# Adaptive layernorm block with channel attention and gated channel-mix feed-forward

A Trainium2 kernel in raw Bass, and a series of changes to it. Each change is traced through the code, then its result is given.

The kernel walks over batch rows `b`, each cut into four chunks of 512 tokens, and overlaps the attention preparation of row `b + 1` with the output and feed-forward steps of row `b`. The sync queue moves rows and chunks, Pool builds constants, computes reciprocal standard deviations and issues accumulating DMAs, the Scalar engine evacuates PSUM and applies activations, the Vector engine takes statistics, normalises, mixes and gates, and the Tensor engine does transposes and matmuls. Many per-chunk buffers have two slots chosen by `j % 2`, while `x_in`, `x2`, `z_t`, `st_a` and `ag_a` have one slot per chunk. Ordering between engines, and between dependent instructions on one engine, is by explicit semaphores, and the counts of many of them grow with the chunk index `i = CH * b + j`.

## The inputs

The reference program's inputs, by name, type and shape:

~~~text
L0_attn_x: float32 [8, 2048, 256]
L0_attn_w_qkv: float32 [256, 1536]
L0_attn_b_qkv: float32 [1536]
L0_attn_w_fc: float32 [512, 256]
L0_attn_b_fc: float32 [256]
L0_attn_gamma: float32 [256]
L0_attn_beta: float32 [256]
L0_ffn_W_r: float32 [256, 256]
L0_ffn_W_k: float32 [256, 256]
L0_ffn_W_v: float32 [256, 256]
L0_ffn_mu_r: float32 [256]
L0_ffn_mu_k: float32 [256]
L0_c: float32 [8, 256]
L0_wmod: float32 [256, 1536]
~~~

## The kernel

This version passes the check below. Parts that the changes do not touch are left out, as marked.

~~~python
from contextlib import ExitStack
import concourse.bass as bass
from concourse import mybir
F32 = mybir.dt.float32
F32R = mybir.dt.float32r
ALU = mybir.AluOpType
ACT = mybir.ActivationFunctionType
AX = mybir.AxisListType.X
P = 128
def adaln_block(nc, x, w_qkv, b_qkv, w_fc, b_fc, gamma, beta, w_r, w_k, w_v, mu_r, mu_k, c, wmod, out):
    B, L, D = x.shape
    HD = w_fc.shape[0]
    DX = 64
    H = HD // DX
    KD = D // P
    NP = H // 2
    CT = 512
    CH = L // CT
    NT = CT // P
    LAST = D - 1
    QK = 2 * HD
    SM_SCALE = float(DX) ** -0.5
    EPS_LN, EPS_ATT = 1e-5, 1e-6
    assert (KD, NP, NT, CH) == (2, 4, 4, 4)
    x_v = x.rearrange("b (j t p) d -> b j p t d", p=P, t=NT)
    out_v = out.rearrange("b (j t p) d -> b j p t d", p=P, t=NT)
    with ExitStack() as ctx:
        def sb(name, shape):
            return ctx.enter_context(nc.sbuf_tensor(name, shape, F32))
        def part(name, shape):
            return ctx.enter_context(nc.sbuf_tensor(name, shape, F32R))
        def bank(name):
            return ctx.enter_context(nc.psum_tensor(name, [P, 512], F32))
        def sem(name):
            return ctx.enter_context(nc.semaphore(name))
        gram = bank("gram")
        tr = [bank(f"tr{h}") for h in range(KD)]
        att = [bank(f"att{q}") for q in range(2)]
        work = [bank(f"work{w}") for w in range(3)]
        def r_banks(alone):
            return (att[0], att[1]) if alone else (work[2], work[0])
        def k_banks(alone):
            return (gram, work[2]) if alone else (work[1], work[2])
        def att_banks(j, alone):
            return tr if alone and j == 1 else att
        ident = sb("ident", [P, P])
        ident_c = sb("ident_c", [P, KD, D])
        last_c = sb("last_c", [P, D])
        neg_half, half, quarter, minus_one, eps_att = (
            sb(n, [P, NT]) for n in ("neg_half", "half", "quarter", "minus_one", "eps_att"))
        wqkv_sb = sb("wqkv_sb", [P, KD, 3 * HD])
        wqk_last = sb("wqk_last", [P, QK])
        bv_col = sb("bv_col", [P, NP])
        wfc_c = sb("wfc_c", [P, NP, D])
        w_r_t = sb("w_r_t", [P, KD, D])
        w_k_t = sb("w_k_t", [P, KD, D])
        w_v_t = sb("w_v_t", [P, KD, D])
        mu_col = sb("mu_col", [P, 2, KD])
        wv_t = sb("wv_t", [P, NP, D])
        th_c = sb("th_c", [P, KD * B])
        silu_u = sb("silu_u", [P, KD * B])
        silu = sb("silu", [P, KD * B])
        mod_col = sb("mod_col", [P, 8, B])
        vb_col = sb("vb_col", [P, NP, B])
        col8 = sb("col8", [B, 2])
        fc_mean = sb("fc_mean", [P, NP])
        scratch = nc.dram_tensor("row_scratch", [B, 5 * D + QK], F32)
        rows = sb("rows", [P, 4, D])
# ... lines 69 to 80 left out
        s_dif = sb("s_dif", [P, NP, DX])
        s_exp = sb("s_exp", [P, NP, DX])
        s_sum = sb("s_sum", [P, NP])
        s_inv = sb("s_inv", [P, NP])
        attn = sb("attn", [P, NP, P])
        m_sb = sb("m_sb", [P, KD, D])
        x_in = sb("x_in", [P, CH, NT, D])
        z = sb("z", [P, 2, NT, D])
        z_t = sb("z_t", [P, CH, KD, CT])
        st_a = sb("st_a", [P, CH, NT, 6])
        ag_a = sb("ag_a", [P, CH, 8, NT])
        ssq = sb("ssq", [P, 2, NT])
        sq = sb("sq", [P, NT, D])
        ve_o = sb("ve_o", [P, 2, NT])
        rs_o = sb("rs_o", [P, 2, NT])
        t_buf = sb("t_buf", [P, NT, D])
        x2 = sb("x2", [P, CH, NT, D])
        st_2 = sb("st_2", [P, 2, NT, 6])
        ag_2 = sb("ag_2", [P, 2, 8, NT])
        z2 = sb("z2", [P, NT, D])
        h2t = sb("h2t", [P, KD, 1 + L])
        mx = sb("mx", [P, 2, 2, KD, CT])
        xr, xk = mx[:, 0], mx[:, 1]
        k_hi, k_lo = (part(n, [P, 2, KD, CT]) for n in ("k_hi", "k_lo"))
        y = sb("y", [P, 2, NT, D])
        dif = t_buf[:].rearrange("p t d -> p (t d)").rearrange("p (k n) -> p k n", k=KD)
        pv_t = gq[:].rearrange("p m (n d) -> p (m n) d", d=D)
        def y_buf(j, alone):
            return x_in[:, j] if alone else y[:, j % 2]
        def k_split(j):
            return k_hi[:, j % 2], k_lo[:, j % 2]
        def o_banks(j, alone):
            return att if alone and j == CH - 1 else work[0:2]
        def mixed(j, alone):
            return (z_t[:, 2 * j - CH], z_t[:, 2 * j - CH + 1]) if alone and j >= CH // 2 else (xr[:, j % 2], xk[:, j % 2])
        wmod_sb = h2t[:, :, 1:1 + 6 * D]
        w_ffn = y[:].rearrange("p s t d -> p (s t d)")[:, 0:3 * KD * D].rearrange(
            "p (n k d) -> p n k d", n=3, k=KD)
        NR = 5 * D + QK
        CB, CA, QB, GB = 0, D, 2 * D, 2 * D + QK
        room8 = mx[0:B].rearrange("p m s k n -> p (m s k n)")
        row8 = room8[:, 0:NR]
        tmp8 = room8[:, NR:NR + 4 * D].rearrange("p (n d) -> p n d", n=4)
        bqk8 = z2[0:B].rearrange("p t d -> p (t d)")
        c_sb, gamma8, beta8, bfc8 = (t_buf[0:B, n] for n in range(4))
        ident_ready = sem("ident_ready")
        const_ready = sem("const_ready")
        pool_step = sem("pool_step")
        c_loaded = sem("c_loaded")
# ... lines 130 to 182 left out
        m_ready = sem("m_ready")
        x_loaded = [sem(f"x_loaded{j}") for j in range(CH)]
        st_a_done = sem("st_a_done")
        ag_a_step = sem("ag_a_step")
        rs_a_ready = sem("rs_a_ready")
        z_ready = sem("z_ready")
        z_turned = sem("z_turned")
        z_used = sem("z_used")
        z_t_ready = sem("z_t_ready")
        x2_rowed = [sem(f"x2_rowed{j}") for j in range(CH)]
        x2_filled = [sem(f"x2_filled{j}") for j in range(CH)]
        att_done = sem("att_done")
        ssq_ready = sem("ssq_ready")
        ve_o_done = sem("ve_o_done")
        rs_o_ready = sem("rs_o_ready")
        t_done = sem("t_done")
        x2_ready = sem("x2_ready")
        st_2_done = sem("st_2_done")
        ag_2_step = sem("ag_2_step")
        rs_2_step = sem("rs_2_step")
        rs_2_ready = sem("rs_2_ready")
        z2_ready = sem("z2_ready")
        z2_turned = sem("z2_turned")
        h2_ready = sem("h2_ready")
        dif_done = sem("dif_done")
        xk_mixed = sem("xk_mixed")
        xr_mixed = sem("xr_mixed")
        k_done = sem("k_done")
        k_pos_ready = sem("k_pos_ready")
        k_sq_ready = sem("k_sq_ready")
        k_hi_ready = sem("k_hi_ready")
        k_lo_ready = sem("k_lo_ready")
        r_done = sem("r_done")
        th_ready = sem("th_ready")
        o_done = sem("o_done")
        ro_ready = sem("ro_ready")
        x2_stored = [sem(f"x2_stored{j}") for j in range(CH)]
        y_end_stored = sem("y_end_stored")
        y_end_ready = sem("y_end_ready")
        y_stored = [sem(f"y_stored{s}") for s in range(2)]
        def wait_past(eng, semaphore, count):
            if not isinstance(count, int) or count > 0:
                eng.wait_ge(semaphore, count)
        block = ctx.enter_context(nc.Block())
        @block.sync
        def _(sp):
            def load_x(b, j):
                sp.dma_start(x_in[:, j], x_v[b, j]).then_inc(x_loaded[j], 16)
            def load_ca_row(b):
                src = scratch[b, CA:CA + D].partition_broadcast(P)
                sp.dma_start(rows[:, 3], src).then_inc(ca_loaded, 16)
            def load_edges(b):
                sp.dma_start(wqk_aug[P - 1:P, KD - 1, :], scratch[b, QB:QB + QK].unsqueeze(0)).then_inc(edge_loaded, 16)
                sp.dma_start(res[P - 1:P, KD - 1, :], scratch[b, CB:CB + D].unsqueeze(0)).then_inc(edge_loaded, 16)
            def load_gates(b):
                src = scratch[b, GB:GB + 2 * D].partition_broadcast(P)
                sp.dma_start(rows[:, 0:2].rearrange("p r d -> p (r d)"), src).then_inc(gates_loaded, 16)
            def load_gb(b):
                src = scratch[b, GB + 2 * D:NR].partition_broadcast(P)
                sp.dma_start(rows[:, 2], src).then_inc(gb_loaded, 16)
            def next_x(b, j):
                sp.wait_ge(z_ready, CH * (b - 1) + j + 1)
                load_x(b, j)
            def next_ca(b):
                sp.wait_ge(m_ready, b)
                sp.wait_ge(wv_ready, b)
                load_ca_row(b)
                load_edges(b)
            def next_gates(b):
                for j in range(CH):
                    sp.wait_ge(x2_rowed[j], 16 * b)
                sp.wait_ge(now_step, 3 * b - 2)
                load_gates(b)
            def next_gb(b):
                sp.wait_ge(now_ready, b)
                load_gb(b)
            def store_x2(b, j):
                sp.wait_ge(x2_ready, CH * b + j + 1)
                sp.dma_start(out_v[b, j], x2[:, j]).then_inc(x2_stored[j], 16)
            def row_x2(b, j):
                sp.dma_start(x2[:, j], rows[:, 1].unsqueeze(1).to_broadcast([P, NT, D])).then_inc(x2_rowed[j], 16)
            def renew_x2(b, j):
                sp.wait_ge(gates_loaded, 16 * (b + 1))
                sp.wait_ge(x2_stored[j], 16 * b)
                sp.wait_ge(z2_ready, CH * (b - 1) + j + 1)
                row_x2(b, j)
            def row_steps(b, far):
                next_gates(b + 1)
                if far:
                    next_x(b + 2, 0)
                    next_x(b + 2, 1)
                store_x2(b, 0)
                renew_x2(b + 1, 0)
                if far:
                    next_x(b + 2, 2)
                store_x2(b, 1)
                renew_x2(b + 1, 1)
                next_gb(b + 1)
                if far:
                    next_x(b + 2, 3)
                store_x2(b, 2)
                renew_x2(b + 1, 2)
                store_x2(b, 3)
                renew_x2(b + 1, 3)
                if far:
                    next_ca(b + 2)
# ... lines 289 to 322 left out
            for q in range(2):
                half = slice(2 * q, 2 * q + 2)
                sp.wait_ge(y_end_ready, q + 1)
                sp.dma_start(out_v[B - 1, CH - 1, :, half], y_buf(CH - 1, True)[:, half]).then_inc(y_end_stored, 16)
            sp.wait_ge(y_stored[0], 16 * B * CH // 2)
            sp.wait_ge(y_stored[1], 16 * (B * CH // 2 - 1))
            sp.wait_ge(y_end_stored, 32)
        @block.gpsimd
        def _(pool):
            def build_constants():
                nc.gpsimd.memset(ident[:], 0.0).then_inc(pool_step, 1)
                nc.gpsimd.memset(ident_c[:], -1.0 / D).then_inc(pool_step, 1)
                nc.gpsimd.memset(last_c[:], -1.0 / D).then_inc(pool_step, 1)
                pool.wait_ge(pool_step, 3)
                nc.gpsimd.affine_select(out=ident[:], in_=ident[:], compare_op=ALU.not_equal, fill=1.0, base=0,
                                        pattern=[[-1, P]], channel_multiplier=1).then_inc(ident_ready, 1)
                nc.gpsimd.affine_select(out=ident_c[:], in_=ident_c[:], compare_op=ALU.not_equal, fill=1.0 - 1.0 / D,
                                        base=0, pattern=[[P, KD], [-1, D]], channel_multiplier=1).then_inc(const_ready, 1)
                nc.gpsimd.memset(last_c[:, LAST:D], 1.0 - 1.0 / D).then_inc(const_ready, 1)
                nc.gpsimd.memset(half[:], 0.5).then_inc(const_ready, 1)
                nc.gpsimd.memset(minus_one[:], -1.0).then_inc(const_ready, 1)
                nc.gpsimd.memset(quarter[:], 0.25).then_inc(const_ready, 1)
                nc.gpsimd.memset(eps_att[:], EPS_ATT).then_inc(const_ready, 1)
                nc.gpsimd.memset(neg_half[:], -0.5).then_inc(const_ready, 1)
                nc.gpsimd.memset(attn[:], 0.0).then_inc(const_ready, 1)
                nc.gpsimd.memset(h2t[:, :, 0:1], 0.0).then_inc(const_ready, 1)
                nc.gpsimd.memset(z[:, :, :, LAST:D], 1.0).then_inc(const_ready, 1)
                pool.wait_ge(const_ready, 10)
            def layernorm_factors(i, st, ag, st_done, ag_step, ready, eps):
                pool.wait_ge(st_done, i + 1)
                nc.gpsimd.tensor_tensor(ag[:, 0], st[:, :, 1], st[:, :, 4], ALU.add)
                nc.gpsimd.tensor_tensor(ag[:, 1], st[:, :, 1], st[:, :, 4], ALU.subtract)
                nc.gpsimd.tensor_tensor(ag[:, 2], st[:, :, 2], st[:, :, 5], ALU.add).then_inc(ag_step, 1)
                pool.wait_ge(ag_step, 4 * i + 1)
                nc.gpsimd.tensor_tensor(ag[:, 3], ag[:, 0], half[:], ALU.mult)
                nc.gpsimd.tensor_tensor(ag[:, 4], ag[:, 1], ag[:, 1], ALU.mult)
                nc.gpsimd.tensor_scalar(ag[:, 5], ag[:, 2], 1.0 / D, eps, ALU.mult, ALU.add).then_inc(ag_step, 1)
                pool.wait_ge(ag_step, 4 * i + 2)
                nc.gpsimd.tensor_tensor(ag[:, 4], ag[:, 4], quarter[:], ALU.mult).then_inc(ag_step, 1)
                pool.wait_ge(ag_step, 4 * i + 3)
                nc.gpsimd.tensor_tensor(ag[:, 6], ag[:, 4], ag[:, 5], ALU.add).then_inc(ag_step, 1)
                pool.wait_ge(ag_step, 4 * i + 4)
                nc.gpsimd.tensor_tensor(ag[:, 7], ag[:, 6], neg_half[:], ALU.pow).then_inc(ready, 1)
            def rstd_a(b, j):
                layernorm_factors(CH * b + j, st_a[:, j], ag_a[:, j], st_a_done, ag_a_step, rs_a_ready, EPS_LN)
            def rstd_2(b, j):
                i, ag = CH * b + j, ag_2[:, j % 2]
                layernorm_factors(i, st_2[:, j % 2], ag, st_2_done, ag_2_step, rs_2_step, EPS_LN)
                nc.gpsimd.tensor_tensor(ag[:, 0], ag[:, 3], minus_one[:], ALU.mult).then_inc(rs_2_step, 1)
                pool.wait_ge(rs_2_step, 2 * i + 2)
                nc.gpsimd.tensor_tensor(ag[:, 1], ag[:, 0], ag[:, 7], ALU.mult).then_inc(rs_2_ready, 1)
            def rstd_o(b, j):
                i, s = CH * b + j, j % 2
                pool.wait_ge(ssq_ready, i + 1)
                nc.gpsimd.tensor_tensor(ve_o[:, s], ssq[:, s], eps_att[:], ALU.add).then_inc(ve_o_done, 1)
                pool.wait_ge(ve_o_done, i + 1)
                nc.gpsimd.tensor_tensor(rs_o[:, s], ve_o[:, s], neg_half[:], ALU.pow).then_inc(rs_o_ready, 1)
            def fill_x2(b, j):
                pool.wait_ge(x2_rowed[j], 16 * (b + 1))
                nc.gpsimd.dma_start(x2[:, j], x_v[b, j], accum_op=ALU.add).then_inc(x2_filled[j], 16)
            def prep_wv(b):
                centre_wv(b)
                bias_wv(b)
            def centre_wv(b):
                pool.wait_ge(ca_loaded, 16 * (b + 1))
                wait_past(pool, m_ready, b)
                nc.gpsimd.tensor_tensor(wv_aug[:], wv_t[:], rows[:, 3].unsqueeze(1).to_broadcast([P, NP, D]),
                                        ALU.mult).then_inc(wv_step, 1)
                pool.wait_ge(wv_step, 2 * b + 1)
                nc.gpsimd.tensor_tensor(wv_aug[:, :, 0:LAST], wv_aug[:, :, 0:LAST],
                                        wv_aug[:, :, LAST:D].to_broadcast([P, NP, LAST]), ALU.subtract).then_inc(wv_step, 1)
            def bias_wv(b):
                pool.wait_ge(wv_step, 2 * b + 2)
                pool.wait_ge(vb_ready, 1)
                nc.gpsimd.tensor_copy(wv_aug[:, :, LAST], vb_col[:, :, b]).then_inc(wv_ready, 1)
            def add_y(b, j, alone=False):
                i = CH * b + j
                pool.wait_ge(ro_ready, 2 * i + 2)
                pool.wait_ge(x2_stored[j], 16 * (b + 1))
                nc.gpsimd.dma_start(out_v[b, j], y_buf(j, alone), accum_op=ALU.add).then_inc(y_stored[j % 2], 16)
            def row_steps(b, first, far):
                n = b + 1
                rstd_o(b, 0)
                if not first:
                    add_y(b - 1, 2)
                    fill_x2(b, 2)
                rstd_2(b, 0)
                if first:
                    rstd_o(b, 1)
                    rstd_a(n, 2)
                    rstd_2(b, 1)
                    rstd_o(b, 2)
                    rstd_a(n, 3)
                else:
                    prep_wv(n)
                    rstd_o(b, 1)
                    rstd_2(b, 1)
                    rstd_o(b, 2)
                    add_y(b - 1, 3)
                    fill_x2(b, 3)
                rstd_2(b, 2)
                rstd_o(b, 3)
                if first:
                    prep_wv(n)
                add_y(b, 0)
                fill_x2(n, 0)
                rstd_2(b, 3)
                if far:
                    rstd_a(n + 1, 0)
                    rstd_a(n + 1, 1)
                add_y(b, 1)
                fill_x2(n, 1)
                if far:
                    rstd_a(n + 1, 2)
                    rstd_a(n + 1, 3)
# ... lines 438 to 454 left out
            for j in range(CH):
                rstd_a(0, j)
            pool.wait_ge(w_copied, 2)
            pool.wait_ge(row8_b_ready, 1)
            centre_wv(0)
            rstd_a(1, 0)
# ... lines 461 to 470 left out
        def _(act):
            def load_weights():
                act.dma_start(bqk8, b_qkv[0:QK].partition_broadcast(B)).then_inc(bias_loaded, 16)
                act.dma_start(bfc8, b_fc.partition_broadcast(B)).then_inc(bias_loaded, 16)
# ... lines 475 to 486 left out
            def tanh_c():
                act.wait_ge(c_turned, 1)
                nc.scalar.activation(th_c[:], work[0][:, 0:KD * B], ACT.Tanh, scale=0.5).then_inc(c_tanh, 1)
            def copy_weights(first, dsts):
                for n, (dst, src) in enumerate(dsts):
                    act.wait_ge(w_turned, first + n + 1)
                    nc.scalar.activation(dst.rearrange("p a d -> p (a d)"), src[:], ACT.Copy).then_inc(w_copied, 1)
            def copy_z_t(b, j):
                i = CH * b + j
                for h in range(KD):
                    act.wait_ge(z_turned, 2 * i + h + 1)
                    nc.scalar.activation(z_t[:, j, h], tr[h][:], ACT.Copy).then_inc(z_t_ready, 1)
            def copy_gram(b):
                act.wait_ge(z_used, CH * (b + 1))
                nc.scalar.activation(g_sb[:, 0], gram[:, 0:D], ACT.Copy)
                nc.scalar.activation(g_sb[:, 1, P:D], gram[:, D:D + P], ACT.Copy).then_inc(g_up_ready, 1)
            def copy_gram_low(b):
                act.wait_ge(gram_turned, b + 1)
                nc.scalar.activation(g_sb[:, 1, 0:P], gram[:, D + P:2 * D], ACT.Copy).then_inc(g_ready, 1)
            def copy_gq(b):
                for m in range(KD):
                    act.wait_ge(gq_done, 2 * b + m + 1)
                    nc.scalar.activation(gq[:, m], att[m][:], ACT.Copy).then_inc(gq_ready, 1)
            def exps(b):
                act.wait_ge(s_dif_ready, b + 1)
                nc.scalar.activation(s_exp[:], s_dif[:], ACT.Exp, scale=SM_SCALE).then_inc(exp_done, 1)
            def copy_pv(b):
                for g in range(2):
# ... lines 515 to 517 left out
            def squares(b, j, alone=False):
                i, s = CH * b + j, j % 2
                wait_past(act, ssq_ready, i)
                for t in range(NT):
                    if t % 2 == 0:
                        act.wait_ge(att_done, 2 * i + t // 2 + 1)
                    ins = nc.scalar.activation(sq[:, t], att_banks(j, alone)[t // 2][:, (t % 2) * D:(t % 2 + 1) * D], ACT.Square,
                                               scale=float(D) ** -0.5, accum_out=ssq[:, s, t:t + 1])
                ins.then_inc(ssq_ready, 1)
            def copy_h2(b, j):
                i = CH * b + j
                for h in range(KD):
                    act.wait_ge(z2_turned, 2 * i + h + 1)
                    nc.scalar.activation(h2t[:, h, 1 + j * CT:1 + (j + 1) * CT], tr[h][:], ACT.Identity,
                                         bias=mod_now[:, h:h + 1], scale=mod_now[:, 2 + h:3 + h]).then_inc(h2_ready, 1)
            def take_r(b, j, alone=False):
                i, y_j = CH * b + j, y_buf(j, alone)
                if not alone:
                    wait_past(act, y_stored[j % 2], 16 * (2 * b + j // 2))
                for q in range(2):
                    act.wait_ge(r_done, 2 * i + q + 1)
                    nc.scalar.activation(y_j[:, 2 * q:2 * q + 2].rearrange("p t d -> p (t d)"), r_banks(alone)[q][:],
                                         ACT.Tanh, scale=0.5).then_inc(th_ready, 1)
            def take_k(b, j, alone=False, halves=(0, 1)):
                i = CH * b + j
                for h in halves:
                    k = k_banks(alone)[h]
                    act.wait_ge(k_done, 2 * i + h + 1)
                    nc.scalar.activation(k[:], k[:], ACT.Relu).then_inc(k_pos_ready, 1)
                    act.wait_ge(k_pos_ready, 2 * i + h + 1)
                    nc.scalar.activation(k[:], k[:], ACT.Square).then_inc(k_sq_ready, 1)
                    act.wait_ge(k_sq_ready, 2 * i + h + 1)
                    nc.scalar.activation(k_split(j)[0][:, h], k[:], ACT.Copy).then_inc(k_hi_ready, 1)
            def prep_base_qk(b):
                act.wait_ge(prep_step, 2 * b + 2)
                for k in range(KD):
                    n = P if k < KD - 1 else P - 1
                    nc.scalar.activation(wqk_aug[0:n, k], wqk_last[0:n], ACT.Copy, scale=neg_d[0:n])
                    ins = nc.scalar.activation(res[0:n, k], ident_c[0:n, k], ACT.Copy, scale=d_now[0:n, k:k + 1])
                ins.then_inc(prep_base, 1)
            def make_z2(b, j):
                i, s = CH * b + j, j % 2
                act.wait_ge(rs_2_ready, i + 1)
                for t in range(NT):
                    ins = nc.scalar.activation(z2[:, t], x2[:, j, t], ACT.Identity, bias=ag_2[:, s, 1, t:t + 1],
                                               scale=ag_2[:, s, 7, t:t + 1])
                ins.then_inc(z2_ready, 1)
            def row_steps(b, first):
                n = b + 1
                squares(b, 0)
                copy_z_t(n, 0)
                prep_base_qk(n)
                if first:
                    squares(b, 1)
                    copy_z_t(n, 1)
                    make_z2(b, 0)
                else:
                    take_r(b - 1, 3)
                    take_k(b - 1, 3)
                    make_z2(b, 0)
                    squares(b, 1)
                    copy_z_t(n, 1)
                copy_h2(b, 0)
                squares(b, 2)
                copy_z_t(n, 2)
                take_r(b, 0)
                make_z2(b, 1)
                take_k(b, 0)
                copy_h2(b, 1)
                squares(b, 3)
                make_z2(b, 2)
                copy_z_t(n, 3)
                copy_gram(n)
                copy_gram_low(n)
                copy_h2(b, 2)
                take_r(b, 1)
                take_k(b, 1)
                copy_gq(n)
                make_z2(b, 3)
                exps(n)
                take_r(b, 2)
                take_k(b, 2, halves=(0,))
                copy_pv(n)
                take_k(b, 2, halves=(1,))
                copy_h2(b, 3)
# ... lines 603 to 647 left out
        def _(dve):
            def make_silu():
                dve.wait_ge(c_tanh, 1)
                nc.vector.scalar_tensor_tensor(silu_u[:], th_c[:], 1.0, work[0][:, 0:KD * B], ALU.add,
                                               ALU.mult).then_inc(row8_step, 1)
                dve.wait_ge(row8_step, 1)
                nc.vector.tensor_scalar(silu[:], silu_u[:], 0.5, None, ALU.mult).then_inc(silu_ready, 1)
            def take_mod_col(half, done, bank):
                dve.wait_ge(done, 1)
                flat = mod_col[:].rearrange("p m b -> p (m b)")
                w = KD * B
                for m, add in ((2 * half, 0.0), (2 * half + 1, 1.0)):
                    ins = nc.vector.tensor_scalar(flat[:, m * w:(m + 1) * w], bank[:, m * w:(m + 1) * w], add, None, ALU.add)
                ins.then_inc(mod_col_ready, 1)
            def rows_a():
                centred = row8[:, CB:CB + D]
                dve.wait_ge(rows_a_done, 1)
                dve.wait_ge(bias_loaded, 16 * 2)
                nc.vector.tensor_scalar(row8[:, CA:CA + D], work[0][0:B, D:2 * D], 1.0, None, ALU.add)
                nc.vector.scalar_tensor_tensor(centred, work[0][0:B, 0:D], 0.0, bfc8, ALU.add, ALU.add,
                                               accum_out=col8[:, 0:1]).then_inc(row8_a_read, 1)
                dve.wait_ge(row8_a_read, 1)
                nc.vector.tensor_scalar(col8[:, 1:2], col8[:, 0:1], 1.0 / D, None, ALU.mult).then_inc(row8_step, 1)
                dve.wait_ge(row8_step, 2)
                nc.vector.tensor_scalar(centred, centred, col8[:, 1:2], None,
                                        ALU.subtract).then_inc(row8_ca_ready, 1)
# ... lines 674 to 685 left out
            def rows_b():
# ... lines 687 to 689 left out
                for n in range(2):
                    src, size, sign = work[0][0:B, n * D:(n + 1) * D], tmp8[:, 2 * n], tmp8[:, 2 * n + 1]
                    nc.vector.tensor_scalar(sign, src, -1.0, None, ALU.mult).then_inc(row8_step, 1)
                    dve.wait_ge(row8_step, steps + 1)
                    nc.vector.tensor_tensor(size, sign, src, ALU.max).then_inc(row8_step, 1)
                    dve.wait_ge(row8_step, steps + 2)
                    nc.vector.tensor_scalar(sign, src, 0.0, 2.0, ALU.is_ge, ALU.mult).then_inc(row8_step, 1)
                    nc.vector.tensor_scalar(size, size, 0.25, None, ALU.max).then_inc(row8_step, 1)
                    dve.wait_ge(row8_step, steps + 4)
                    nc.vector.scalar_tensor_tensor(size, sign, -1.0, size, ALU.add, ALU.mult).then_inc(row8_step, 1)
                    dve.wait_ge(row8_step, steps + 5)
                    steps += 5
                nc.vector.tensor_tensor(row8[:, GB:GB + D], tmp8[:, 0], gamma8, ALU.mult)
                nc.vector.tensor_tensor(row8[:, GB + D:GB + 2 * D], tmp8[:, 0], beta8, ALU.mult)
                nc.vector.tensor_scalar(row8[:, GB + 2 * D:NR], tmp8[:, 2], 0.5, None, ALU.mult).then_inc(row8_b_ready, 1)
            def centre_fc():
                dve.wait_ge(wfc_loaded, 16)
                nc.vector.tensor_reduce(fc_mean[:], wfc_c[:], AX, ALU.add).then_inc(fc_step, 1)
                dve.wait_ge(fc_step, 1)
                nc.vector.tensor_scalar(fc_mean[:], fc_mean[:], 1.0 / D, None, ALU.mult).then_inc(fc_step, 1)
                dve.wait_ge(fc_step, 2)
                for p in range(NP):
                    ins = nc.vector.tensor_scalar(wfc_c[:, p], wfc_c[:, p], fc_mean[:, p:p + 1], None, ALU.subtract)
                ins.then_inc(fc_ready, 1)
            def stats_a(b, j):
                i = CH * b + j
                dve.wait_ge(x_loaded[j], 16 * (b + 1))
                for t in range(NT):
                    ins = nc.vector.bn_stats(st_a[:, j, t], x_in[:, j, t])
                ins.then_inc(st_a_done, 1)
            def make_z(b, j, first=False):
                i = CH * b + j
                dve.wait_ge(rs_a_ready, i + 1)
                if not (first and j < 2):
                    dve.wait_ge(z_used, i - 1)
                for t in range(NT):
                    ins = nc.vector.tensor_scalar(z[:, j % 2, t, 0:LAST], x_in[:, j, t, 0:LAST], ag_a[:, j, 3, t:t + 1],
                                                  ag_a[:, j, 7, t:t + 1], ALU.subtract, ALU.mult)
                ins.then_inc(z_ready, 1)
            def make_x2(b, j, mixes=None, alone=False):
                i, s = CH * b + j, j % 2
                wait_past(dve, xk_mixed, CH * b + (max(j - 1, 0) if mixes is None else mixes))
                dve.wait_ge(rs_o_ready, i + 1)
                for t in range(NT):
                    ins = nc.vector.scalar_tensor_tensor(t_buf[:, t], att_banks(j, alone)[t // 2][:, (t % 2) * D:(t % 2 + 1) * D],
                                                         rs_o[:, s, t:t + 1], g_row[:], ALU.mult, ALU.mult)
                ins.then_inc(t_done, 1)
                dve.wait_ge(t_done, i + 1)
                dve.wait_ge(x2_filled[j], 16 * (b + 1))
                nc.vector.tensor_tensor(x2[:, j], t_buf[:], x2[:, j], ALU.add).then_inc(x2_ready, 1)
            def stats_2(b, j):
                i, s = CH * b + j, j % 2
                dve.wait_ge(x2_ready, i + 1)
                for t in range(NT):
                    ins = nc.vector.bn_stats(st_2[:, s, t], x2[:, j, t])
                ins.then_inc(st_2_done, 1)
            def mix(b, j, made=None, alone=False):
                i = CH * b + j
                if not alone:
                    wait_past(dve, r_done, 2 * i - 2)
                    wait_past(dve, k_done, 2 * i - 2)
                wait_past(dve, xk_mixed, i)
                dve.wait_ge(x2_ready, CH * b + (min(j + 2, CH) if made is None else made))
                dve.wait_ge(h2_ready, 2 * i + 2)
                prev = h2t[:, :, j * CT:(j + 1) * CT]
                nc.vector.tensor_tensor(dif, h2t[:, :, 1 + j * CT:1 + (j + 1) * CT], prev, ALU.subtract).then_inc(dif_done, 1)
                dve.wait_ge(dif_done, i + 1)
                for n, (dst, ready) in enumerate(zip(mixed(j, alone), (xr_mixed, xk_mixed))):
                    for h in range(KD):
                        ins = nc.vector.scalar_tensor_tensor(dst[:, h], dif[:, h], mu_col[:, n, h:h + 1], prev[:, h],
                                                             ALU.mult, ALU.add)
                    ins.then_inc(ready, 1)
            def low_k(b, j, alone=False):
                i = CH * b + j
                for h in range(KD):
                    dve.wait_ge(k_hi_ready, 2 * i + h + 1)
                    hi, lo = k_split(j)
                    nc.vector.tensor_tensor(lo[:, h], k_banks(alone)[h][:], hi[:, h].bitcast(F32), ALU.subtract).then_inc(k_lo_ready, 1)
            def gate_o(b, j, alone=False, add=False):
                i, y_j = CH * b + j, y_buf(j, alone)
                dve.wait_ge(th_ready, 2 * i + 2)
                for q in range(2):
                    dve.wait_ge(o_done, 2 * i + q + 1)
                    half = y_j[:, 2 * q:2 * q + 2].rearrange("p t d -> p (t d)")
                    nc.vector.scalar_tensor_tensor(half, half, 1.0, o_banks(j, alone)[q][:], ALU.add, ALU.mult).then_inc(ro_ready, 1)
                    if add:
                        dve.wait_ge(ro_ready, 2 * i + q + 1)
                        nc.vector.tensor_tensor(half, half, x2[:, j, 2 * q:2 * q + 2].rearrange("p t d -> p (t d)"),
                                                ALU.add).then_inc(y_end_ready, 1)
            def take_g(b):
                dve.wait_ge(gates_loaded, 16 * (b + 1))
# ... lines 781 to 783 left out
            def take_wvf(b, alone=False):
# ... lines 785 to 789 left out
                nc.vector.tensor_tensor(wvf, w_v_t[:], rows[:, 2].unsqueeze(1).to_broadcast([P, KD, D]),
                                        ALU.mult).then_inc(now_step, 1)
                dve.wait_ge(now_step, 3 * b + 2)
                nc.vector.tensor_copy(wvf_hi[:], wvf).then_inc(now_step, 1)
# ... lines 794 to 796 left out
            def prep_now(b):
                dve.wait_ge(ca_loaded, 16 * (b + 1))
                nc.vector.tensor_scalar(neg_d[:], rows[:, 3, LAST:D], -1.0, None, ALU.mult).then_inc(prep_step, 1)
                nc.vector.tensor_copy(d_now[:], mod_col[:, 2:4, b]).then_inc(prep_step, 1)
            def prep_qk(b):
                dve.wait_ge(prep_base, b + 1)
                for k in range(KD):
                    n = P if k < KD - 1 else P - 1
                    nc.vector.scalar_tensor_tensor(wqk_aug[0:n, k], wqkv_sb[0:n, k, 0:QK], d_now[0:n, k:k + 1],
                                                   wqk_aug[0:n, k], ALU.mult, ALU.add)
                    ins = nc.vector.scalar_tensor_tensor(res[0:n, k], last_c[0:n], neg_d[0:n], res[0:n, k],
                                                         ALU.mult, ALU.add)
# ... lines 809 to 822 left out
            def softmax_norm(b):
                dve.wait_ge(exp_done, b + 1)
                nc.vector.tensor_reduce(s_sum[:], s_exp[:], AX, ALU.add).then_inc(sm_step, 1)
                dve.wait_ge(sm_step, 4 * b + 3)
                nc.vector.reciprocal(s_inv[:], s_sum[:]).then_inc(sm_step, 1)
# ... lines 828 to 833 left out
            def make_m(b):
                dve.wait_ge(m_done, b + 1)
                dve.wait_ge(edge_loaded, 32 * (b + 1))
                nc.vector.tensor_tensor(m_sb[:].rearrange("p k d -> p (k d)"), gram[:],
                                        res[:].rearrange("p k d -> p (k d)"), ALU.add).then_inc(m_ready, 1)
            def row_steps(b, first, far):
                n = b + 1
                take_g(b)
                prep_now(n)
                make_x2(b, 0)
                stats_2(b, 0)
                if first:
                    stats_a(n, 2)
                    stats_a(n, 3)
                    make_x2(b, 1)
                    stats_2(b, 1)
                    make_z(n, 2)
                else:
                    prep_qk(n)
                    low_k(b - 1, 3)
                    make_z(n, 2)
                    make_x2(b, 1)
                    stats_2(b, 1)
                mix(b, 0)
                if first:
                    prep_qk(n)
                else:
                    gate_o(b - 1, 3)
                take_wvf(b)
                make_x2(b, 2)
                stats_2(b, 2)
                low_k(b, 0)
                make_z(n, 3)
                mix(b, 1)
                gate_o(b, 0)
                make_x2(b, 3)
                mix(b, 2)
                low_k(b, 1)
                stats_2(b, 3)
                if far:
                    stats_a(n + 1, 0)
                gate_o(b, 1)
                softmax_dif(n)
                if far:
                    stats_a(n + 1, 1)
                softmax_norm(n)
                if far:
                    make_z(n + 1, 0)
                    make_z(n + 1, 1)
                    stats_a(n + 1, 2)
                low_k(b, 2)
                make_m(n)
                mix(b, 3)
                if far:
                    stats_a(n + 1, 3)
                gate_o(b, 2)
            def last_row(b):
# ... lines 891 to 900 left out
                mix(b, 1, made=3)
                make_x2(b, 3, mixes=2, alone=True)
                take_wvf(b, alone=True)
                low_k(b, 0)
                stats_2(b, 3)
                mix(b, 2, alone=True)
                gate_o(b, 0)
                low_k(b, 1, alone=True)
                mix(b, 3, alone=True)
                gate_o(b, 1, alone=True)
                low_k(b, 2, alone=True)
                low_k(b, 3, alone=True)
                gate_o(b, 2, alone=True)
                gate_o(b, 3, alone=True, add=True)
            make_silu()
            stats_a(0, 0)
            stats_a(0, 1)
            rows_a()
            dve.wait_ge(const_ready, 10)
            make_z(0, 0, first=True)
            take_mod_col(0, mod_a_done, att[0])
            stats_a(0, 2)
            make_z(0, 1, first=True)
            stats_a(0, 3)
            make_z(0, 2, first=True)
            rows_bias()
            prep_now(0)
            make_z(0, 3, first=True)
            dve.wait_ge(wqkv_loaded, 16)
            prep_qk(0)
            rows_b()
            centre_fc()
            stats_a(1, 0)
            stats_a(1, 1)
            softmax_dif(0)
            take_vb()
            softmax_norm(0)
# ... lines 938 to 949 left out
        def _(pe):
# ... lines 951 to 956 left out
            def warm(n):
                for _ in range(n):
                    nc.tensor.transpose(gram[:, 0:P], ident[:], ident[:])
            def turn_c():
# ... lines 961 to 966 left out
                warm(22)
            def mod_columns(half, bank):
                for n in range(4):
                    m = 6 * half + n
                    for k in range(KD):
                        ins = mm(bank[:, (4 * half + n) * B:(4 * half + n + 1) * B], wmod_sb[:, k, m * P:(m + 1) * P],
                                 silu[:, k * B:(k + 1) * B], start=(k == 0), stop=(k == KD - 1))
                return ins
# ... lines 975 to 1005 left out
            def mod_b_columns():
                pe.wait_ge(row8_a_ready, 1)
                mod_columns(1, work[2]).then_inc(mod_b_done, 1)
# ... lines 1009 to 1123 left out
            def turn_gram(b):
                pe.wait_ge(g_up_ready, b + 1)
                nc.tensor.transpose(gram[:, D + P:2 * D], g_sb[:, 0, P:D], ident[:]).then_inc(gram_turned, 1)
# ... lines 1127 to 1157 left out
            def row_steps(b, first):
                n = b + 1
                attention(b, 0)
                turn_and_gram(n, 0)
                if not first:
                    ffn_r(b - 1, 3)
                    ffn_k(b - 1, 3)
                attention(b, 1)
                if not first:
                    ffn_out(b - 1, 3)
                turn_and_gram(n, 1)
                turn_z2(b, 0)
                attention(b, 2)
                turn_and_gram(n, 2)
                ffn_r(b, 0)
                ffn_k(b, 0)
                turn_z2(b, 1)
                attention(b, 3)
                ffn_out(b, 0)
                turn_and_gram(n, 3)
                turn_z2(b, 2)
                turn_gram(n)
                ffn_r(b, 1)
                ffn_k(b, 1)
                gram_q(n)
                ffn_out(b, 1)
                scores(n)
                ffn_r(b, 2)
                ffn_k(b, 2)
                wv_attn(n)
                turn_z2(b, 3)
                make_m(n)
                ffn_out(b, 2)
# ... lines 1191 to 1238 left out
_INS = ['L0_attn_x', 'L0_attn_w_qkv', 'L0_attn_b_qkv', 'L0_attn_w_fc', 'L0_attn_b_fc', 'L0_attn_gamma', 'L0_attn_beta',
        'L0_ffn_W_r', 'L0_ffn_W_k', 'L0_ffn_W_v', 'L0_ffn_mu_r', 'L0_ffn_mu_k', 'L0_c', 'L0_wmod']
def kernel(**inputs):
# ... lines 1242 to 1247 left out
    for name in _INS:
        a = _np.ascontiguousarray(inputs[name])
        arrays[f"in_{name}_dram"] = a
        args.append(nc.dram_tensor(f"in_{name}_dram", a.shape, _mybir.dt.from_np(a.dtype), kind="ExternalInput").ap())
    shape = arrays["in_L0_attn_x_dram"].shape
    args.append(nc.dram_tensor("out_0_dram", shape, _mybir.dt.float32, kind="ExternalOutput").ap())
# ... lines 1254 to 1257 left out
~~~

## The check

Each version is built for the chip and then run in the instruction-level simulator with its race detector on. The run must end, and the outputs must be finite and agree with the reference within bounds. A version can fail by a data race (a PSUM bank conflict among them), a semaphore race, a deadlock, NaN or inf, wrong values, a read of memory that it has not written, or a refusal by the build. The simulator fills memory that was never written with NaN and refuses most reads of bytes that still belong to an earlier tile.

## Change 1, to the kernel above

~~~diff
--- before.py
+++ after.py
@@ -340,7 +340,6 @@
                                         base=0, pattern=[[P, KD], [-1, D]], channel_multiplier=1).then_inc(const_ready, 1)
                 nc.gpsimd.memset(last_c[:, LAST:D], 1.0 - 1.0 / D).then_inc(const_ready, 1)
                 nc.gpsimd.memset(half[:], 0.5).then_inc(const_ready, 1)
-                nc.gpsimd.memset(minus_one[:], -1.0).then_inc(const_ready, 1)
                 nc.gpsimd.memset(quarter[:], 0.25).then_inc(const_ready, 1)
                 nc.gpsimd.memset(eps_att[:], EPS_ATT).then_inc(const_ready, 1)
                 nc.gpsimd.memset(neg_half[:], -0.5).then_inc(const_ready, 1)
~~~

The change deletes the Pool memset that fills `minus_one` with -1.0 and increments `const_ready`, and leaves the rest of the kernel as it was. Two things are to be checked: whether `minus_one` holds -1.0 when `rstd_2` multiplies by it, and whether the increments of `const_ready` reach the count that Pool and the Vector engine wait for.

`rstd_2` computes `ag[:, 0]` as `ag[:, 3]` times `minus_one[:]`, and the deleted memset is the line that put -1.0 there. The buffer is still declared, so the product would read bytes never written, which is a fault. It is not met first: `rstd_2(0, 0)` begins by waiting for `st_2_done`, which the Vector engine raises in `stats_2`, and that comes after its own wait on `const_ready`.

The lines left that raise `const_ready` are the `affine_select` of `ident_c` and the memsets of `last_c[:, LAST:D]`, `half`, `quarter`, `eps_att`, `neg_half`, `attn`, `h2t[:, :, 0:1]` and `z[:, :, :, LAST:D]`. That is nine increments of 1, while `pool.wait_ge(const_ready, 10)` and `dve.wait_ge(const_ready, 10)` both ask for 10.

Pool stops at the end of `build_constants`. The Vector engine stops in front of `make_z(0, 0, first=True)`, so `z_ready` stays at 0 and the Tensor engine has no `z` to turn. `z_turned` stays at 0, and `copy_z_t(0, 0)` waits for 1 on the Scalar engine. Every increment is spent, and the kernel deadlocks.

Verdict: it deadlocks.

Result: the version deadlocked.

~~~text
DeadlockException: Deadlock detected!
simulate(): machine quiescent with 44 timeline(s) still parked — deadlock:
  core 0 I-1221: parked on SemWait { wait: SyncWait { sync_type: semaphore, id: 166, ant_name: Some("z_turned"), wait_mode: sem_ge_imm, wait_value: Some(1), wait_reg: None }, receive_overhead_ns: 8 }
  core 0 I-1223: parked on DeviceAcquire { device: Engine { engine: Activation, component: WAIT_STAGE }, role: OTHER, parts: DeviceParts { mask: 65535, mode: 0 } }
  core 0 I-1225: parked on DeviceAcquire { device: Engine { engine: Activation, component: WAIT_STAGE }, role: OTHER, parts: DeviceParts { mask: 65535, mode: 0 } }
  core 0 I-1227: parked on DeviceAcquire { device: Engine { engine: Activation, component: WAIT_STAGE }, role: OTHER, parts: DeviceParts { mask: 65535, mode: 0 } }
[cut]
~~~

## Change 2, to the kernel above

~~~diff
--- before.py
+++ after.py
@@ -96,7 +96,12 @@
         t_buf = sb("t_buf", [P, NT, D])
         x2 = sb("x2", [P, CH, NT, D])
         st_2 = sb("st_2", [P, 2, NT, 6])
-        ag_2 = sb("ag_2", [P, 2, 8, NT])
+        ag_2 = sb("ag_2", [P, 2, NT, 2])
+        neg_2 = sb("neg_2", [P, 2, NT])
+        st_seen = sb("st_seen", [P, 2, 1])
+        ve_2 = sb("ve_2", [P, 2, NT])
+        rs_2 = sb("rs_2", [P, 2, NT])
+        nm_2 = sb("nm_2", [P, 2, NT])
         z2 = sb("z2", [P, NT, D])
         h2t = sb("h2t", [P, KD, 1 + L])
         mx = sb("mx", [P, 2, 2, KD, CT])
@@ -198,8 +203,9 @@
         t_done = sem("t_done")
         x2_ready = sem("x2_ready")
         st_2_done = sem("st_2_done")
-        ag_2_step = sem("ag_2_step")
-        rs_2_step = sem("rs_2_step")
+        ag_2_done = sem("ag_2_done")
+        rs_2_done = sem("rs_2_done")
+        ve_2_done = sem("ve_2_done")
         rs_2_ready = sem("rs_2_ready")
         z2_ready = sem("z2_ready")
         z2_turned = sem("z2_turned")
@@ -340,37 +346,35 @@
                                         base=0, pattern=[[P, KD], [-1, D]], channel_multiplier=1).then_inc(const_ready, 1)
                 nc.gpsimd.memset(last_c[:, LAST:D], 1.0 - 1.0 / D).then_inc(const_ready, 1)
                 nc.gpsimd.memset(half[:], 0.5).then_inc(const_ready, 1)
-                nc.gpsimd.memset(minus_one[:], -1.0).then_inc(const_ready, 1)
                 nc.gpsimd.memset(quarter[:], 0.25).then_inc(const_ready, 1)
                 nc.gpsimd.memset(eps_att[:], EPS_ATT).then_inc(const_ready, 1)
                 nc.gpsimd.memset(neg_half[:], -0.5).then_inc(const_ready, 1)
                 nc.gpsimd.memset(attn[:], 0.0).then_inc(const_ready, 1)
                 nc.gpsimd.memset(h2t[:, :, 0:1], 0.0).then_inc(const_ready, 1)
                 nc.gpsimd.memset(z[:, :, :, LAST:D], 1.0).then_inc(const_ready, 1)
-                pool.wait_ge(const_ready, 10)
-            def layernorm_factors(i, st, ag, st_done, ag_step, ready, eps):
-                pool.wait_ge(st_done, i + 1)
+                pool.wait_ge(const_ready, 9)
+            def rstd_a(b, j):
+                i, st, ag = CH * b + j, st_a[:, j], ag_a[:, j]
+                pool.wait_ge(st_a_done, i + 1)
                 nc.gpsimd.tensor_tensor(ag[:, 0], st[:, :, 1], st[:, :, 4], ALU.add)
                 nc.gpsimd.tensor_tensor(ag[:, 1], st[:, :, 1], st[:, :, 4], ALU.subtract)
-                nc.gpsimd.tensor_tensor(ag[:, 2], st[:, :, 2], st[:, :, 5], ALU.add).then_inc(ag_step, 1)
-                pool.wait_ge(ag_step, 4 * i + 1)
+                nc.gpsimd.tensor_tensor(ag[:, 2], st[:, :, 2], st[:, :, 5], ALU.add).then_inc(ag_a_step, 1)
+                pool.wait_ge(ag_a_step, 4 * i + 1)
                 nc.gpsimd.tensor_tensor(ag[:, 3], ag[:, 0], half[:], ALU.mult)
                 nc.gpsimd.tensor_tensor(ag[:, 4], ag[:, 1], ag[:, 1], ALU.mult)
-                nc.gpsimd.tensor_scalar(ag[:, 5], ag[:, 2], 1.0 / D, eps, ALU.mult, ALU.add).then_inc(ag_step, 1)
-                pool.wait_ge(ag_step, 4 * i + 2)
-                nc.gpsimd.tensor_tensor(ag[:, 4], ag[:, 4], quarter[:], ALU.mult).then_inc(ag_step, 1)
-                pool.wait_ge(ag_step, 4 * i + 3)
-                nc.gpsimd.tensor_tensor(ag[:, 6], ag[:, 4], ag[:, 5], ALU.add).then_inc(ag_step, 1)
-                pool.wait_ge(ag_step, 4 * i + 4)
-                nc.gpsimd.tensor_tensor(ag[:, 7], ag[:, 6], neg_half[:], ALU.pow).then_inc(ready, 1)
-            def rstd_a(b, j):
-                layernorm_factors(CH * b + j, st_a[:, j], ag_a[:, j], st_a_done, ag_a_step, rs_a_ready, EPS_LN)
+                nc.gpsimd.tensor_scalar(ag[:, 5], ag[:, 2], 1.0 / D, EPS_LN, ALU.mult, ALU.add).then_inc(ag_a_step, 1)
+                pool.wait_ge(ag_a_step, 4 * i + 2)
+                nc.gpsimd.tensor_tensor(ag[:, 4], ag[:, 4], quarter[:], ALU.mult).then_inc(ag_a_step, 1)
+                pool.wait_ge(ag_a_step, 4 * i + 3)
+                nc.gpsimd.tensor_tensor(ag[:, 6], ag[:, 4], ag[:, 5], ALU.add).then_inc(ag_a_step, 1)
+                pool.wait_ge(ag_a_step, 4 * i + 4)
+                nc.gpsimd.tensor_tensor(ag[:, 7], ag[:, 6], neg_half[:], ALU.pow).then_inc(rs_a_ready, 1)
             def rstd_2(b, j):
-                i, ag = CH * b + j, ag_2[:, j % 2]
-                layernorm_factors(i, st_2[:, j % 2], ag, st_2_done, ag_2_step, rs_2_step, EPS_LN)
-                nc.gpsimd.tensor_tensor(ag[:, 0], ag[:, 3], minus_one[:], ALU.mult).then_inc(rs_2_step, 1)
-                pool.wait_ge(rs_2_step, 2 * i + 2)
-                nc.gpsimd.tensor_tensor(ag[:, 1], ag[:, 0], ag[:, 7], ALU.mult).then_inc(rs_2_ready, 1)
+                i, s = CH * b + j, j % 2
+                pool.wait_ge(ve_2_done, i + 1)
+                nc.gpsimd.tensor_tensor(rs_2[:, s], ve_2[:, s], neg_half[:], ALU.pow).then_inc(rs_2_done, 1)
+                pool.wait_ge(rs_2_done, i + 1)
+                nc.gpsimd.tensor_tensor(nm_2[:, s], neg_2[:, s], rs_2[:, s], ALU.mult).then_inc(rs_2_ready, 1)
             def rstd_o(b, j):
                 i, s = CH * b + j, j % 2
                 pool.wait_ge(ssq_ready, i + 1)
@@ -559,8 +563,8 @@
                 i, s = CH * b + j, j % 2
                 act.wait_ge(rs_2_ready, i + 1)
                 for t in range(NT):
-                    ins = nc.scalar.activation(z2[:, t], x2[:, j, t], ACT.Identity, bias=ag_2[:, s, 1, t:t + 1],
-                                               scale=ag_2[:, s, 7, t:t + 1])
+                    ins = nc.scalar.activation(z2[:, t], x2[:, j, t], ACT.Identity, bias=nm_2[:, s, t:t + 1],
+                                               scale=rs_2[:, s, t:t + 1])
                 ins.then_inc(z2_ready, 1)
             def row_steps(b, first):
                 n = b + 1
@@ -743,6 +747,15 @@
                 for t in range(NT):
                     ins = nc.vector.bn_stats(st_2[:, s, t], x2[:, j, t])
                 ins.then_inc(st_2_done, 1)
+                dve.wait_ge(st_2_done, i + 1)
+                wait_past(dve, rs_2_ready, i - 1)
+                nc.vector.tensor_copy(st_seen[:, s], st_2[:, s, 0, 0:1])
+                for t in range(NT):
+                    ins = nc.vector.bn_aggr(ag_2[:, s, t], st_2[:, s, t])
+                ins.then_inc(ag_2_done, 1)
+                dve.wait_ge(ag_2_done, i + 1)
+                nc.vector.tensor_scalar(neg_2[:, s], ag_2[:, s, :, 0], -1.0, None, ALU.mult)
+                nc.vector.tensor_scalar(ve_2[:, s], ag_2[:, s, :, 1], EPS_LN, None, ALU.add).then_inc(ve_2_done, 1)
             def mix(b, j, made=None, alone=False):
                 i = CH * b + j
                 if not alone:
@@ -916,7 +929,7 @@
             stats_a(0, 0)
             stats_a(0, 1)
             rows_a()
-            dve.wait_ge(const_ready, 10)
+            dve.wait_ge(const_ready, 9)
             make_z(0, 0, first=True)
             take_mod_col(0, mod_a_done, att[0])
             stats_a(0, 2)
~~~

The change moves the second layernorm's mean and variance into `stats_2` with `bn_aggr`, leaves `rstd_2` the power and one product, and drops the `minus_one` memset. Two things are to be checked: whether the `rs_2_ready` wait in `stats_2` can always be met and protects `neg_2` and `ve_2` until `rstd_2` has read them, and whether `const_ready` reaches every count awaited.

Ahead of `stats_2` for chunk `i`, `row_steps` runs `make_x2`, which waits for `rs_o_ready` at `i + 1`. Pool raises that in `rstd_o` of chunk `i`, and its order puts `rstd_2` of chunk `i - 2` earlier: `rstd_2(b, 0)` before `rstd_o(b, 2)`, `rstd_2(b, 1)` before `rstd_o(b, 3)`, and a row's last two before the next row's `rstd_o(b, 0)`. The product that brings `rs_2_ready` to `i - 1` is thus already issued, so the new wait is met in the rows that `row_steps` covers; the order of the last row is partly left out. For `i` of 0 and 1 `wait_past` emits none.

With `CH` of 4, slot `s = j % 2` was last used by chunk `i - 2`. Pool reads its `ve_2` in the power, waits for `rs_2_done`, then reads `neg_2` in the product that raises `rs_2_ready`. A count of `i - 1` follows both reads, so the slot is rewritten safely. Pool rewrites `rs_2` and `nm_2` for chunk `i` after `stats_2` of chunk `i`, which in `row_steps` stands behind `mix` of chunk `i - 2`. That `mix` waits for `h2_ready`, raised by `copy_h2`, which follows `make_z2` of chunk `i - 2` on the Scalar engine, so these slots have been read as well.

`build_constants` raises `const_ready` nine times: `ident_c`, `last_c`, `half`, `quarter`, `eps_att`, `neg_half`, `attn`, `h2t` and `z`. `pool.wait_ge(const_ready, 9)` and `dve.wait_ge(const_ready, 9)` match that count. `rstd_2` now reads `neg_2`, which the Vector engine already negated, in place of a product with `minus_one`.

Verdict: it passes the check.

Result: the version passed the check.

## Change 3, to the kernel above

~~~diff
--- before.py
+++ after.py
@@ -916,7 +916,7 @@
             stats_a(0, 0)
             stats_a(0, 1)
             rows_a()
-            dve.wait_ge(const_ready, 10)
+            dve.wait_ge(const_ready, 9)
             make_z(0, 0, first=True)
             take_mod_col(0, mod_a_done, att[0])
             stats_a(0, 2)
~~~

The change lowers the Vector engine's wait on `const_ready` ahead of the first `make_z` from 10 to 9, while Pool still makes ten increments and waits for 10. Two things are to be checked: whether the memset of `z[:, :, :, LAST:D]` is ordered before the first read of that column, and whether every constant the Vector engine reads afterwards, such as `last_c` in `prep_qk`, is complete by then.

The memset of `z[:, :, :, LAST:D]` is the last of the ten lines that raise `const_ready`. The TensorE page of the Trainium skill says that GPSIMD is strict FIFO per Q7 core, so a count of 9 stands for the nine earlier lines, and the Vector engine may pass while this memset still runs. It then enters `make_z(0, 0, first=True)`, whose first instruction waits for `rs_a_ready` at 1. Pool raises that in `rstd_a(0, 0)`, which reads `half`, `quarter` and `neg_half` and so runs behind `build_constants`, closed by `pool.wait_ge(const_ready, 10)`. `rs_a_ready` at 1 therefore implies all ten increments. `make_z` writes only columns `0:LAST`, and a reader of the finished tile follows `z_ready`, raised by `make_z` after that wait. The column is complete before it is read.

`last_c` is filled by a first memset, awaited through `pool_step`, and completed by its `LAST:D` memset, the second of the ten increments. `prep_qk(0)` stands after `make_z(0, 0, first=True)` on the Vector engine, hence behind the same `rs_a_ready` wait. Whatever that engine reads later is behind it too, so no constant is read early.

Verdict: it passes the check.

Result: the version passed the check.
